# A change to a kernel

A Trainium2 kernel in raw Bass. Each change is traced through the code before it is run; then its result is given, and at the end why.

## The inputs

From the reference program:

~~~python
kernel_name = 'mk_conv_attn_hybrid_d4_conv_nchw512_r4_a5e32b'
~~~

The reference program's inputs, by name, type and shape:

~~~text
x: float32 [4, 128, 16, 16]
L0_conv_norm_gamma: float32 [128]
L0_conv_norm_beta: float32 [128]
L0_conv_wq: float32 [128, 128]
L0_conv_bq: float32 [128]
L0_conv_wk: float32 [128, 128]
L0_conv_bk: float32 [128]
L0_conv_wv: float32 [128, 128]
L0_conv_bv: float32 [128]
L0_conv_wp: float32 [128, 128]
L0_conv_bp: float32 [128]
L1_conv_squeeze_w: float32 [16, 128]
L1_conv_squeeze_b: float32 [16]
L1_conv_expand1x1_w: float32 [64, 16]
L1_conv_expand1x1_b: float32 [64]
L1_conv_expand3x3_w: float32 [64, 16, 3, 3]
L1_conv_expand3x3_b: float32 [64]
L2_attn_Wq: float32 [128, 128]
L2_attn_Wk: float32 [128, 128]
L2_attn_Wv: float32 [128, 128]
L2_attn_Wo: float32 [128, 128]
L2_ffn_weight: float32 [128, 128]
L2_ffn_bias: float32 [128]
L3_attn_W_K: float32 [8, 16, 128]
L3_attn_W_Q: float32 [8, 16, 128]
L3_attn_W_V: float32 [8, 16, 128]
L3_attn_W_O: float32 [128, 128]
L3_ffn_W_router: float32 [128, 8]
L3_ffn_W1: float32 [8, 128, 512]
L3_ffn_b1: float32 [8, 512]
L3_ffn_W2: float32 [8, 512, 128]
L3_ffn_b2: float32 [8, 128]
~~~

## The kernel

This version passes the check below. Parts that the changes do not touch are left out, as marked.

~~~python
from contextlib import ExitStack
import concourse.bass as bass
from concourse import mybir
ALU = mybir.AluOpType
ACT = mybir.ActivationFunctionType
AX = mybir.AxisListType
F32 = mybir.dt.float32
BF16 = mybir.dt.bfloat16
F32R = mybir.dt.float32r
U32 = mybir.dt.uint32
C = 128
B, HH, WW = 4, 16, 16
LANES = 2
T = HH * WW
TT = T // 128
NT = B * TT
# ... lines 17 to 22 left out
E, HID = 8, 512
HC = HID // 128
UNITS = 6
TOK = B * T
BLOCKS = 2 * E
RING = 4
PIECES = 4
NEG = -1e30
ROUND = 1.5 * 2.0 ** 23
WIDTHS = dict(
# ... lines 33 to 39 stand in the diff
for _name, _width in WIDTHS.items():
    AT[_name] = _at
    _at += _width
PACKED = _at
FIRST = AT["wq"]
EARLY = AT["aq"]
GAMMA, BETA, BQ, BK, BV, BP, BSQ, BCONV = range(8)
def build(nc, x, packed, w1, w2, routes, out):
    with ExitStack() as ctx:
        attention_memory = ExitStack()
        def sb(name, shape, dt=F32, scope=ctx):
            return scope.enter_context(nc.sbuf_tensor(name, shape, dt))
        def each(name, shape, dt=F32, n=B, scope=ctx):
            return [sb(f"{name}{i}", shape, dt, scope) for i in range(n)]
        def sem(name):
            return ctx.enter_context(nc.semaphore(name))
        def sems(name, n=B):
            return [sem(f"{name}{i}") for i in range(n)]
        bank = [ctx.enter_context(nc.psum_tensor(f"bank{i}", [128, 512], F32)) for i in range(8)]
        two = [bank[4 * (n % 2) + 2 * (n // 2):][:2] for n in range(B)]
        lane = [bank[4 * (n % 2):][:4] for n in range(B)]
        h_bank = [lane[0][0], lane[0][1], lane[1][0], lane[1][1]]
        y_bank = [lane[0][3], lane[1][3]]
        r_bank = [h_bank[HC - 1], lane[0][2]]
        pk = sb("pk", [128, PACKED])
        def const(name, lo=0, hi=None):
            return pk[:, AT[name] + lo:AT[name] + (WIDTHS[name] if hi is None else hi)]
        def vec(i):
            return pk[:, AT["vecs"] + i:AT["vecs"] + i + 1]
        ident = const("ident")
        ident_bf = const("ident_bf").bitcast(BF16)
        neghalf = sb("neghalf", [128, B])
        idle_work = sb("idle_work", [128, 512], BF16)
        bq_scaled = sb("bq_scaled", [128, 1])
        w_fold = sb("w_fold", [128, 128])
        b_fold = sb("b_fold", [128, 1])
        w_sum = sb("w_sum", [128, 2])
# ... lines 77 to 82 stand in the diff
        gsq = sb("gsq", [128, B])
        gve = sb("gve", [128, B])
        grstd = sb("grstd", [128, B])
        ga = sb("ga", [128, B])
        gb = sb("gb", [128, B])
        stats = each("stats", [128, TT, 9])
        mv = each("mv", [128, TT, 2])
        rstd = each("rstd", [128, TT])
# ... lines 91 to 93 left out
        t = each("t", [128, TT, 128])
        ht = each("ht", [128, TT, 128])
        hT = each("hT", [128, T])
        fy = each("fy", [128, TT, 128], n=2)
        fz = each("fz", [128, TT, 128], n=2)
        vh = each("vh", [128, TT, 2 * (HG * HP + HD)])
        lg = sb("lg", [128, NT, E])
        top = sb("top", [128, NT, 8])
        topi = sb("topi", [128, NT, 8], U32)
        topf = sb("topf", [128, NT, 2])
        gap = sb("gap", [128, NT])
        den = sb("den", [128, NT])
        gate = sb("gate", [128, NT, 2])
        oneh = sb("oneh", [128, NT, E])
# ... lines 108 to 132 left out
        rb = each("rb", [128, TT, HEADS, HD], n=2, scope=attention_memory)
        rT = each("rT", [128, T], n=2, scope=attention_memory)
        attnT = each("attnT", [128, TT, 128], n=2, scope=attention_memory)
# ... lines 136 to 139 left out
        hb = each("hb", [128, HC, 512], n=2)
        hhi = each("hhi", [128, HC, 512], F32R, n=2)
        hlo = each("hlo", [128, HC, 512], F32R, n=2)
        sb("outputs_of_attention", [128, 3 * 1024])
        yc = each("yc", [128, 512], n=2)
        comb_b = each("comb_b", [128, 512], n=RING)
        combT = sb("combT", [E, TOK])
        group_in = sem("group_in")
        consts_in, consts2_in, out_stored = (sem(n) for n in ("consts_in", "consts2_in", "out_stored"))
        x_in = sems("x_in")
        idle_work_ready = sem("idle_work_ready")
        w_in = sems("w_in", 2)
# ... lines 152 to 157 stand in the diff
            fold_full, fold_ready, x1_ready = (sem(n) for n in (
                "qk_full", "v_full", "qk_ready", "v_ready", "s0_full", "max0_ready", "exp0_done", "p0_ready",
# ... lines 160 to 167 stand in the diff
        kM_ready, kM2_ready, av_ready = (sems(n, LANES) for n in ("kM_ready", "kM2_ready", "av_ready"))
        mixed, rb_ready, rT_full, rT_ready, attn_ready, wo_full, t_ready = (
            sems(n, LANES) for n in ("mixed", "rb_ready", "rT_full", "rT_ready", "attn_ready", "wo_full", "t_ready"))
        unseen_zeroed = sems("unseen_zeroed")
        s_full, max_ready, exp_done, pT_full, pT_ready = (
            sems(n) for n in ("s_full", "max_ready", "exp_done", "pT_full", "pT_ready"))
        ffn_full, ffn_copied, quantized, ffn_step, x3_ready = (
            sems(n, LANES) for n in ("ffn_full", "ffn_copied", "quantized", "ffn_step", "x3_ready"))
        lg_full, lg_ready = (sems(n, LANES) for n in ("lg_full", "lg_ready"))
        xlo_ready = sem("xlo_ready")
        gap_ready, exp_gap, comb_ready, combT_full, combT_ready, routes_stored = (
            sem(n) for n in ("gap_ready", "exp_gap", "comb_ready", "combT_full", "combT_ready", "routes_stored"))
        comb_in = sems("comb_in", RING)
        w_upper, w_ready = sem("w_upper"), sem("w_ready")
        h_full, h_ready, hlo_ready = sem("h_full"), sem("h_ready"), sem("hlo_ready")
        hhi_ready = [sem("hhi_even_ready"), sem("hhi_odd_ready")]
        y_full, yc_ready, acc_ready = sem("y_full"), sem("yc_ready"), sem("acc_ready")
        A_WQ, A_WK, A_WV, A_WO = ([const(f"{layer}{n}") for layer in "ac"] for n in "qkvo")
        A_MASK = [[const(f"{kind}{i}").bitcast(BF16) for i in range(TT)] for kind in ("band", "causal")]
        PAIRS = ((0, 1), (2, 3))
        LANE_NORMS = ((0, 0), (0, 1), (1, 0), (2, 0), (1, 1), (2, 1), (3, 0), (3, 1))
        LAST_NORM, LAST_ROUTES = 2, 6
# ... lines 190 to 195 stand in the diff
            return (a, n - LANES) if n >= LANES else (a - 1, n + LANES)
        def later(a, n):
            return (a, n + LANES) if n < LANES else (a + 1, n - LANES)
        def norm_bank(j, n):
            return (two[n][0], lane[n][2], lane[n][0], lane[n][2])[j]
        def logits_at(n):
            return lane[n][2][:, 0:TT * E]
# ... lines 203 to 227 left out
        def tiles(ap):
            return ap.rearrange("q (i c) -> q i c", i=TT)
        block = ctx.enter_context(nc.Block())
        @block.sync
        def _(sp):
            for n in range(B - 1):
                sp.dma_start(xs[n][:, :], x[n]).then_inc(x_in[n], 16)
            sp.dma_start(pk[:, FIRST:EARLY], packed[:, FIRST:EARLY]).then_inc(consts_in, 16)
            sp.dma_start(pk[:, EARLY:PACKED], packed[:, EARLY:PACKED]).then_inc(consts2_in, 16)
# ... lines 237 to 251 left out
            for h in range(2):
# ... lines 253 to 256 left out
                for blk in range(h * E, (h + 1) * E):
# ... lines 258 to 260 left out
                sp.wait_ge(acc_ready, h * E + E)
# ... lines 262 to 267 left out
        def _(pool):
            G = nc.gpsimd
            G.memset(neghalf[:, :], -0.5).then_inc(pool_pre, 1)
            for n in range(B):
                G.memset(stats[n][:, :, 6:8], 0.0)
                G.memset(stats[n][:, :, 8:9], 128 * 1e-5)
                G.memset(spad[n][:, :, :], 0.0).then_inc(pool_pre, 1)
                G.memset(vh[n][:, :, :], 0.0).then_inc(pool_pre, 1)
            pool.wait_ge(pool_pre, 1 + 2 * B)
# ... lines 277 to 284 stand in the diff
                y, z = fy[l], fz[l]
                G.tensor_tensor(z[:, :, :], z[:, :, :], y[:, :, :], ALU.subtract).then_inc(ffn_step[l], 1)
                pool.wait_ge(ffn_step[l], 2 * done + 1)
                G.tensor_tensor(z[:, :, :], z[:, :, :], y[:, :, :], ALU.add).then_inc(ffn_step[l], 1)
                pool.wait_ge(ffn_step[l], 2 * done + 2)
                G.tensor_tensor(t[n][:, :, :], t[n][:, :, :], z[:, :, :], ALU.add).then_inc(x3_ready[l], 1)
            def lower_tokens(n):
                cols = slice(n * T, (n + 1) * T)
                pool.wait_ge(lnT_ready[n % 2], normed(3, n))
                G.tensor_tensor(xlo[:, cols], hT[n][:, :], xhi[:, cols].bitcast(F32), ALU.subtract
                                ).then_inc(xlo_ready, 1)
            def masked_keys(a, n):
                pool.wait_ge(k_parts_ready[n % 2], passed(a, n) + 1)
                for h in range(HG, HEADS):
                    last = G.tensor_scalar(kM[n % 2][:, h, :], k_parts[n % 2][:, h // HG, :].bitcast(F32),
                                           const("headmask", h, h + 1), 1.0, ALU.mult, ALU.mult)
                last.then_inc(kM2_ready[n % 2], 1)
            for j in range(2):
                for p, ns in enumerate(PAIRS):
                    pool.wait_ge(ve_ready, 2 * j + p + 1)
                    of = slice(ns[0], ns[-1] + 1)
                    G.tensor_tensor(grstd[:, of], gve[:, of], neghalf[:, of], ALU.pow).then_inc(rstd_ready, 1)
            def zero_unseen(n):
                pool.wait_ge(pT0_full, n + 1)
                G.memset(prob[n][:, 0:2, :].rearrange("q b (h k) -> q (b h) k", k=T)[:, :, 0:BAND_FROM], 0.0
                         ).then_inc(unseen_zeroed[n], 1)
            def split_weights(e, i):
# ... lines 312 to 316 left out
                G.tensor_copy(w_hi[e][:, layer, cols], w_raw[e % 2][:, layer, cols]).then_inc(w_upper, 1)
                pool.wait_ge(w_upper, e * PIECES + i + 1)
                G.tensor_tensor(w_lo[e][:, layer, cols], w_raw[e % 2][:, layer, cols],
                                w_hi[e][:, layer, cols].bitcast(F32), ALU.subtract).then_inc(w_ready, 1)
                pool.wait_ge(w_ready, e * PIECES + i + 1)
            def binarized_weight():
                pool.wait_ge(w_mean_read, 1)
                fw = const("fw")
                G.tensor_scalar(w_less[:, :], fw, w_mean[:, 0:1], 1.0, ALU.is_lt, ALU.mult).then_inc(w_eff_step, 1)
                G.tensor_scalar(w_eff[:, :], fw, w_mean[:, 0:1], 1.0, ALU.is_gt, ALU.mult).then_inc(w_eff_step, 1)
                pool.wait_ge(w_eff_step, 2)
                G.tensor_tensor(w_eff[:, :], w_eff[:, :], w_less[:, :], ALU.subtract).then_inc(w_eff_step, 1)
                pool.wait_ge(w_eff_step, 3)
                G.tensor_tensor(w_eff[:, :], w_eff[:, :], fw, ALU.subtract).then_inc(w_eff_step, 1)
                pool.wait_ge(w_eff_step, 4)
                G.tensor_tensor(w_eff[:, :], w_eff[:, :], fw, ALU.add).then_inc(w_eff_step, 1)
                pool.wait_ge(w_eff_step, 5)
                G.tensor_scalar(w_eff[:, :], w_eff[:, :], w_mean[:, 1:2], 1.0, ALU.mult, ALU.mult
                                ).then_inc(w_eff_ready, 1)
            for n in range(B):
                zero_unseen(n)
            power(0, 0)
            power(0, 1)
            power(0, 2)
# ... lines 341 to 347 stand in the diff
            split_weights(0, 2)
            split_weights(0, 3)
            split_weights(1, 0)
# ... lines 351 to 353 left out
            split_weights(2, 0)
            split_weights(2, 1)
            masked_keys(0, 2)
# ... lines 357 to 388 stand in the diff
            masked_keys(1, 2)
            power(3, 1)
            power(3, 0)
            after_norm(3, 0)
            after_norm(3, 1)
# ... lines 394 to 415 left out
        def _(act):
            act.dma_start(pk[:, 0:FIRST], packed[:, 0:FIRST]).then_inc(group_in, 16)
            act.dma_start(xs[B - 1][:, :], x[B - 1]).then_inc(x_in[B - 1], 16)
            act.wait_ge(group_in, 16)
            nc.scalar.activation(bq_scaled[:, :], vec(BQ), ACT.Copy, scale=float(C) ** -0.5).then_inc(act_pre, 1)
            act.wait_ge(act_pre, 1)
            act.wait_ge(pool_pre, 1 + 2 * B)
            def copy(dst, src, scale=1.0):
                return nc.scalar.activation(dst, src, ACT.Copy, scale=scale)
            def turned(j, n):
                act.wait_ge(lnT_full[n % 2], normed(j, n))
                if j == 3:
                    copy(xhi[:, n * T:(n + 1) * T], norm_bank(j, n)[:, 0:T])
# ... lines 429 to 434 stand in the diff
                     ).then_inc(k_hi_ready[n % 2], 1)
            def upper_queries(a, n):
                act.wait_ge(aq_full[n % 2], passed(a, n) + 1)
                if passed(a, n):
                    b, m = earlier(a, n)
                    act.wait_ge(s_full[m], (b + 1) * UNITS)
                copy(q_hi[n % 2][:, :, :], lane[n][0][:, :].rearrange("r (g t) -> r g t", g=2), float(HD) ** -0.5
                     ).then_inc(q_hi_ready[n % 2], 1)
            def masked_keys(a, n, pair):
                act.wait_ge(k_parts_ready[n % 2], passed(a, n) + 1)
                for h in unit_heads(n, 2 * pair):
                    last = copy(kM[n % 2][:, h, :], k_parts[n % 2][:, 0, :].bitcast(F32),
                                const("headmask", h, h + 1))
# ... lines 448 to 461 left out
            def probs_turned(a, n, u):
                act.wait_ge(pT_full[n], a * UNITS + u + 1)
                if u >= 2:
                    act.wait_ge(mixed[n % 2], passed(a, n) * UNITS + u - 1)
                copy(probT[n][:, u % 2, :], lane[n][2][:, :]).then_inc(pT_ready[n], 1)
# ... lines 467 to 470 left out
            def turn_routes(h):
                act.wait_ge(combT_full, h + 1)
                copy(combT[:, h * 512:(h + 1) * 512], r_bank[h][0:E, :]).then_inc(combT_ready, 1)
            def hidden(blk, chunks=range(HC)):
# ... lines 475 to 477 left out
                for j in chunks:
                    act.wait_ge(h_full, blk * HC + j + 1)
# ... lines 480 to 485 left out
            def inverse_sums_turned(a, n):
                act.wait_ge(rT_full[n % 2], passed(a, n) + 1)
                copy(rT[n % 2][:, :], lane[n][2][:, 0:T]).then_inc(rT_ready[n % 2], 1)
            def first_queries(n):
                act.wait_ge(qk_full, n + 1)
                nc.scalar.activation(q[n][:, :], two[n][0][:, 0:T], ACT.Identity, bias=bq_scaled[:, :],
                                     scale=float(C) ** -0.5).then_inc(qk_ready, 1)
# ... lines 493 to 503 left out
            def first_probs_turned(n):
                act.wait_ge(pT0_full, n + 1)
                copy(probT[n][:, 0, :], two[n][1][:, :]).then_inc(pT0_ready, 1)
# ... lines 507 to 511 left out
            def squeezed(n):
                act.wait_ge(sq_full, n + 1)
                for g in range(2):
                    last = nc.scalar.activation(
                        spad[n][32 * g:32 * g + 32, 1:HH + 1, 2 - g:2 - g + WW],
                        two[n][1][32 * g:32 * g + 32, 0:T].rearrange("c (y x) -> c y x", y=HH), ACT.Relu,
                        bias=vec(BSQ)[32 * g:32 * g + 32, :])
                last.then_inc(spad_ready, 1)
            def convolved(n):
                act.wait_ge(conv_full, n + 1)
                nc.scalar.activation(conv_out[n][:, :], two[n][0][:, 0:T], ACT.Relu, bias=vec(BCONV)
# ... lines 523 to 534 left out
            first_exps(2)
            first_probs_turned(0)
            first_probs_turned(1)
# ... lines 538 to 543 stand in the diff
            convolved(1)
            squeezed(2)
            squeezed(3)
# ... lines 547 to 571 left out
            exps(0, 1, 4)
            probs_turned(0, 1, 3)
            exps(0, 0, 5)
            upper_queries(0, 3)
            exps(0, 1, 5)
            upper_keys(0, 2)
            probs_turned(0, 0, 5)
            upper_keys(0, 3)
            probs_turned(0, 1, 5)
            inverse_sums_turned(0, 0)
            masked_keys(0, 3, 0)
            inverse_sums_turned(0, 1)
# ... lines 584 to 694 left out
        def _(pe):
            mm = nc.tensor.matmul
            def group_stats(j, p):
                pe.wait_ge(cs_ready, 2 * j + p + 1)
                ns = PAIRS[p]
# ... lines 700 to 706 stand in the diff
                if j == 2:
# ... lines 708 to 714 stand in the diff
                last.then_inc(lnT_full[n % 2], 1)
# ... lines 716 to 731 stand in the diff
                    pe.wait_ge(exp_done[m], (b + 1) * UNITS)
                for g in range(2):
                    last = mm(lane[n][1][:, g * T:(g + 1) * T], A_WK[a][:, g * 128:(g + 1) * 128], hT[n][:, :],
                              start=True, stop=True)
                last.then_inc(ak_full[n % 2], 1)
            def project_queries(a, n):
                pe.wait_ge(lnT_ready[n % 2], normed(2 * a, n))
                if passed(a, n):
                    b, m = earlier(a, n)
                    pe.wait_ge(exp_done[m], b * UNITS + UNITS - 1)
                for g in range(2):
                    last = mm(lane[n][0][:, g * T:(g + 1) * T], A_WQ[a][:, g * 128:(g + 1) * 128], hT[n][:, :],
                              start=True, stop=True)
# ... lines 745 to 750 stand in the diff
                last.then_inc(atv_full[n % 2], 1)
            def scores(a, n, u):
                if u == 0:
                    pe.wait_ge(q_lo_ready[n % 2], passed(a, n) + 1)
                if u in (0, 1):
                    pe.wait_ge(kM_ready[n % 2], 2 * passed(a, n) + u + 1)
                if u == SECOND_HALF:
                    pe.wait_ge(kM2_ready[n % 2], passed(a, n) + 1)
                if u == 1:
                    pe.wait_ge(av_ready[n % 2], passed(a, n) + 1)
# ... lines 761 to 765 left out
                dst = lane[n][u % 2][:, :].rearrange("q (h k) -> q h k", k=width)
                g = heads[0] // HG
                for part in (q_hi, q_lo):
                    mm(dst[:, :, keys], part[n % 2][:, g, i * 128:(i + 1) * 128],
                       kM[n % 2][:, heads[0]:heads[-1] + 1, keys],
                       start=(part is q_hi), stop=False, skip_group_check=True)
                seen = slice(128, T) if (a, i) == (1, 1) else keys
                dst = dst[:, :, seen]
                mask = A_MASK[a][i][:, seen].unsqueeze(1).to_broadcast(list(dst.shape))
                mm(dst, ident_bf, mask, start=False, stop=True, skip_group_check=True).then_inc(s_full[n], 1)
            def turn_probs(a, n, u):
# ... lines 777 to 780 left out
                elif p:
                    pe.wait_ge(t_ready[n % 2], p)
                if u == 1:
                    j = (0, 1, 1, 3)[p]
                    pe.wait_ge(lnT_ready[n % 2], normed(j, other(n)))
                    if j:
                        pe.wait_ge((ffn_copied if j == 1 else lg_ready)[n % 2], other(n) // 2 + 1)
# ... lines 788 to 791 left out
            def mix(a, ns, u):
                for n in ns:
# ... lines 794 to 799 left out
                    if u == 0 and not p:
                        pe.wait_ge(ln_ve[n % 2], normed(0, other(n)))
# ... lines 802 to 815 left out
            def turn_inverse_sums(a, n):
                pe.wait_ge(rb_ready[n % 2], passed(a, n) + 1)
# ... lines 818 to 822 left out
            def project_out(a, n):
                pe.wait_ge(attn_ready[n % 2], passed(a, n) + 1)
# ... lines 825 to 836 left out
            def hidden(blk, chunks=range(HC)):
# ... lines 838 to 843 left out
                for j in chunks:
                    if blk >= 1:
                        pe.wait_ge(h_ready, (blk - 1) * HC + j + 1)
                        if j % 2 == 0:
                            pe.wait_ge(hhi_ready[0], (blk - 1) * HC // 2 + j // 2 + 1)
# ... lines 849 to 855 left out
                    mm(h_bank[j][:, :], w_lo[e][:, 0, chunk], xhi[:, cols], start=False, stop=True).then_inc(h_full, 1)
            def down(blk, part=0, cols=slice(0, 512)):
# ... lines 858 to 860 left out
                for j in range(HC):
                    chunk = slice(j * 128, (j + 1) * 128)
                    pe.wait_ge(hhi_ready[j % 2], blk * HC // 2 + j // 2 + 1)
                    mm(sums, w_hi[e][:, 1, chunk], hhi[blk % 2][:, j, cols], start=(j == 0), stop=False)
                    mm(sums, w_lo[e][:, 1, chunk], hhi[blk % 2][:, j, cols], start=False, stop=False)
                    pe.wait_ge(hlo_ready, blk * HC + j + 1)
# ... lines 867 to 869 left out
            def keep_clock(free, times):
                for _ in range(times):
                    mm(free, idle_work[:, 0:128], idle_work[:, 0:free.shape[1]], start=True, stop=True)
            def first_project(n):
                pe.wait_ge(hn_ready, n + 1)
                mm(two[n][0][:, 0:T], const("wq"), hn[n][:, :], start=True, stop=True)
                mm(two[n][0][:, T:2 * T], const("wk"), hn[n][:, :], start=True, stop=True).then_inc(qk_full, 1)
# ... lines 877 to 888 left out
            def first_turn(n):
                pe.wait_ge(p0_ready, n + 1)
                pe.wait_ge(v_ready, n + 1)
                for kt in range(TT):
                    for i in range(TT):
                        last = nc.tensor.transpose(
                            two[n][1][:, kt * T + i * 128:kt * T + (i + 1) * 128],
                            prob[n][:, 0, i * T + kt * 128:i * T + (kt + 1) * 128], ident)
                last.then_inc(pT0_full, 1)
            def first_mix(n):
                pe.wait_ge(pT0_ready, n + 1)
                for kt in range(TT):
                    last = mm(two[n][0][:, 0:T], v0[n][:, kt * 128:(kt + 1) * 128],
                              probT[n][:, 0, kt * T:(kt + 1) * T], start=(kt == 0), stop=(kt == TT - 1))
                last.then_inc(av0_full, 1)
            def fold():
                mm(two[1][1][:, 0:128], const("wv"), const("wp"), start=True, stop=True)
                mm(two[1][1][:, 128:129], const("wp"), vec(BV), start=True, stop=True).then_inc(fold_full, 1)
            def turn_tokens(n):
                pe.wait_ge(x2_ready, n + 1)
                for i in range(TT):
                    last = nc.tensor.transpose(two[n][1][:, i * 128:(i + 1) * 128],
                                               x1[n][:, i * 128:(i + 1) * 128], ident)
# ... lines 912 to 921 stand in the diff
                last.then_inc(conv_full, 1)
            def weight_means():
                pe.wait_ge(w_sums_ready, 1)
                mm(two[0][1][:, 8:10], const("mean"), w_sum[:, :], start=True, stop=True).then_inc(w_means_ready, 1)
            rest_a = two[3][1][:, :]
            rest_b = two[0][0][:, :]
            pe.wait_ge(idle_work_ready, 1)
            keep_clock(rest_a, 8)
            pe.wait_ge(group_in, 16)
            group_stats(0, 0)
            keep_clock(rest_a, 5)
            group_stats(0, 1)
            keep_clock(rest_a, 1)
# ... lines 935 to 951 left out
            first_mix(1)
            first_turn(2)
            weight_means()
# ... lines 955 to 962 stand in the diff
            convolve(0)
            convolve(1)
            squeeze(2)
# ... lines 966 to 1004 left out
            scores(0, 1, 5)
            turn_probs(0, 1, 3)
            turn_probs(0, 0, 4)
            project_queries(0, 3)
            turn_probs(0, 1, 4)
            project_keys(0, 2)
            turn_probs(0, 0, 5)
            mix(0, PAIRS[0], 3)
            project_keys(0, 3)
            turn_probs(0, 1, 5)
            turn_inverse_sums(0, 0)
# ... lines 1016 to 1175 left out
        def _(dve):
# ... lines 1177 to 1187 left out
            def first_stats(j, n, src):
                if j == 0:
                    dve.wait_ge(x_in[n], 16)
                else:
                    dve.wait_ge(x1_ready, n + 1)
                done[n] = mark(V.bn_stats(stats[n][:, 0, 0:6], src[n][:, :]))
            def group_moments(j, p):
# ... lines 1195 to 1201 left out
                V.tensor_tensor(cmv[:, of, 1], cmv[:, of, 1], csq[:, of], ALU.add).then_inc(cs_ready, 1)
# ... lines 1203 to 1210 left out
            def norm_variance(ns):
# ... lines 1212 to 1216 left out
                for n in ns:
# ... lines 1218 to 1220 left out
                    last.then_inc(ln_ve[n % 2], 1)
            def norm(j, n):
                dve.wait_ge(ln_rstd[n % 2], normed(j, n))
                for i in range(TT):
                    last = V.tensor_scalar(ht[n][:, i, :], t[n][:, i, :], mv[n][:, i, 0:1], rstd[n][:, i:i + 1],
                                           ALU.subtract, ALU.mult)
                last.then_inc(ln_h[n % 2], 1)
            def lower_keys(a, n):
                dve.wait_ge(k_hi_ready[n % 2], passed(a, n) + 1)
                low = k_parts[n % 2][64:128, :, :]
                V.tensor_tensor(low, lane[n][1][64:128, :].rearrange("r (g t) -> r g t", g=2), low.bitcast(F32),
                                ALU.subtract).then_inc(k_parts_ready[n % 2], 1)
            def lower_queries(a, n):
                dve.wait_ge(q_hi_ready[n % 2], passed(a, n) + 1)
                V.scalar_tensor_tensor(q_lo[n % 2][:, :, :], lane[n][0][:, :].rearrange("r (g t) -> r g t", g=2),
                                       float(HD) ** -0.5, q_hi[n % 2][:, :, :].bitcast(F32), ALU.mult, ALU.subtract
                                       ).then_inc(q_lo_ready[n % 2], 1)
            def masked_keys(a, n, pair):
                dve.wait_ge(k_parts_ready[n % 2], passed(a, n) + 1)
# ... lines 1240 to 1242 left out
                V.tensor_tensor(kM[n % 2][:, heads, :],
                                k_parts[n % 2][:, 0:1, :].bitcast(F32).to_broadcast(shape),
                                const("headmask")[:, heads].unsqueeze(2).to_broadcast(shape), ALU.mult
# ... lines 1246 to 1251 stand in the diff
            def largest(a, n, u):
                dve.wait_ge(s_full[n], a * UNITS + u + 1)
                heads = unit_heads(n, u)
                V.tensor_reduce(negmax[n][:, unit_query(u), heads[0]:heads[-1] + 1],
                                lane[n][u % 2][:, :].rearrange("q (h k) -> q h k", h=len(heads))[:, :, unit_keys(a, u)],
# ... lines 1257 to 1269 left out
            def gates(h):
                of = slice(h * NT // 2, (h + 1) * NT // 2)
                shape = [128, NT // 2, E]
                def wide(ap):
                    return ap.unsqueeze(2).to_broadcast(shape)
                iota = const("iota").unsqueeze(1).to_broadcast(shape)
# ... lines 1276 to 1278 left out
                step(V.tensor_tensor(gate[:, of, 1], gap[:, of], gate[:, of, 0], ALU.mult))
                V.tensor_tensor(comb[:, of, :], iota, wide(topf[:, of, 0]), ALU.is_equal)
                step(V.tensor_tensor(oneh[:, of, :], iota, wide(topf[:, of, 1]), ALU.is_equal))
                V.tensor_tensor(comb[:, of, :], comb[:, of, :], wide(gate[:, of, 0]), ALU.mult)
                step(V.tensor_tensor(oneh[:, of, :], oneh[:, of, :], wide(gate[:, of, 1]), ALU.mult))
                V.tensor_tensor(comb[:, of, :], comb[:, of, :], oneh[:, of, :], ALU.add).then_inc(comb_ready, 1)
            def split_hidden(blk, chunks=range(HC)):
# ... lines 1286 to 1290 left out
                for j in chunks:
                    dve.wait_ge(h_ready, blk * HC + j + 1)
                    if j % 2 == 1:
                        V.tensor_copy(hhi[blk % 2][:, j, :], hb[blk % 2][:, j, :]).then_inc(hhi_ready[1], 1)
                    dve.wait_ge(hhi_ready[j % 2], blk * HC // 2 + j // 2 + 1)
                    V.tensor_tensor(hlo[blk % 2][:, j, :], hb[blk % 2][:, j, :], hhi[blk % 2][:, j, :].bitcast(F32),
                                    ALU.subtract).then_inc(hlo_ready, 1)
            def copy_probs(a, n, u):
                dve.wait_ge(pT_full[n], a * UNITS + u + 1)
                if u >= 2:
                    dve.wait_ge(mixed[n % 2], passed(a, n) * UNITS + u - 1)
# ... lines 1302 to 1309 stand in the diff
            def inverse_sums(a, n):
                dve.wait_ge(exp_done[n], (a + 1) * UNITS)
                step(V.reciprocal(rinv[n][:, :, :], sums[n][:, :, :]))
                V.tensor_copy(rb[n % 2][:, :, :, :], rinv[n][:, :, :].unsqueeze(3).to_broadcast([128, TT, HEADS, HD])
                              ).then_inc(rb_ready[n % 2], 1)
            def normalize(a, n):
                dve.wait_ge(rT_ready[n % 2], passed(a, n) + 1)
                dve.wait_ge(mixed[n % 2], (passed(a, n) + 1) * UNITS)
                V.tensor_tensor(attnT[n % 2][:, :, :], lane[n][3][:, 0:T].rearrange("d (n q) -> d n q", n=TT),
                                rT[n % 2][:, :].rearrange("d (n q) -> d n q", n=TT), ALU.mult).then_inc(attn_ready[n % 2], 1)
            def add_attention(a, n):
                l, p = n % 2, passed(a, n)
                dve.wait_ge(wo_full[l], p + 1)
                V.tensor_tensor(t[n][:, :, :], tiles(lane[n][2][:, 0:T]), t[n][:, :, :], ALU.add
                                ).then_inc(t_ready[l], 1)
                dve.wait_ge(t_ready[l], p + 1)
            def quantize(n):
                dve.wait_ge(ffn_copied[n % 2], n // 2 + 1)
                y, z = fy[n % 2], fz[n % 2]
                step(V.tensor_scalar(z[:, :, :], y[:, :, :], -1.0, 1.0, ALU.max, ALU.min))
                step(V.tensor_scalar(z[:, :, :], z[:, :, :], 7.0, ROUND, ALU.mult, ALU.add))
                V.tensor_scalar(z[:, :, :], z[:, :, :], ROUND, 1.0 / 7.0,
                                ALU.subtract, ALU.mult).then_inc(quantized[n % 2], 1)
            def logits(n):
                dve.wait_ge(lg_full[n % 2], n // 2 + 1)
                V.tensor_copy(lg[:, n * TT:(n + 1) * TT, :],
                              logits_at(n).rearrange("q (i e) -> q i e", i=TT)).then_inc(lg_ready[n % 2], 1)
# ... lines 1337 to 1344 left out
            def normed_input(n):
                dve.wait_ge(dve_step, done[n])
                V.tensor_scalar(hn[n][:, :], xs[n][:, :], ga[:, n:n + 1], gb[:, n:n + 1],
                                ALU.mult, ALU.subtract).then_inc(hn_ready, 1)
            def first_values(n):
                dve.wait_ge(v_full, n + 1)
                V.tensor_copy(v0[n][:, :], two[n][1][:, 0:T]).then_inc(v_ready, 1)
# ... lines 1352 to 1362 left out
            def first_residual(n):
                dve.wait_ge(av0_full, n + 1)
                V.scalar_tensor_tensor(x1[n][:, :], two[n][0][:, 0:T], b_fold[:, :], xs[n][:, :], ALU.add, ALU.add
                                       ).then_inc(x1_ready, 1)
            def normed_residual(n):
                dve.wait_ge(rstd_ready, 2 + n // 2 + 1)
                V.tensor_scalar(hn[n][:, :], x1[n][:, :], gmv[:, n, 0:1], grstd[:, n:n + 1],
                                ALU.subtract, ALU.mult).then_inc(hn_ready, 1)
# ... lines 1371 to 1375 left out
            def weight_means():
                dve.wait_ge(w_means_ready, 1)
                V.tensor_copy(w_mean[:, :], two[0][1][:, 8:10]).then_inc(w_mean_read, 1)
            def squeezed(n):
# ... lines 1380 to 1382 left out
                V.tensor_scalar(spad[n][64:96, 1:HH + 1, 0:WW],
                                two[n][1][64:96, 0:T].rearrange("c (y x) -> c y x", y=HH), vec(BSQ)[64:96, :], 0.0,
                                ALU.add, ALU.max).then_inc(spad2_ready, 1)
            def second_residual(n):
                dve.wait_ge(conv_ready, n + 1)
                V.tensor_tensor(x1[n][:, :], x1[n][:, :], conv_out[n][:, :], ALU.add).then_inc(x2_ready, 1)
# ... lines 1389 to 1450 left out
            norm(0, 0)
            second_residual(3)
            norm(0, 1)
# ... lines 1454 to 1464 left out
            largest(0, 1, 0)
            largest(0, 1, 1)
            largest(0, 0, 1)
# ... lines 1468 to 1475 stand in the diff
            largest(0, 0, 4)
            largest(0, 1, 4)
            copy_probs(0, 0, 2)
# ... lines 1479 to 1495 left out
            largest(0, 3, 0)
            add_attention(0, 1)
            copy_values(0, 3)
# ... lines 1499 to 1509 stand in the diff
            quantize(1)
            add_bias(0)
            largest(0, 2, 3)
            quantize(0)
            largest(0, 3, 4)
            largest(0, 3, 5)
            quantized_variance(1)
# ... lines 1517 to 1524 stand in the diff
            inverse_sums(0, 2)
            lower_keys(1, 1)
# ... lines 1527 to 1535 left out
            largest(1, 1, 0)
            add_attention(0, 3)
            add_attention(0, 2)
# ... lines 1539 to 1549 stand in the diff
            quantize(3)
            largest(1, 1, 4)
            add_bias(2)
            largest(1, 0, 3)
            quantize(2)
            quantized_variance(3)
            largest(1, 1, 5)
# ... lines 1557 to 1565 stand in the diff
            lower_keys(1, 3)
            lower_keys(1, 2)
            masked_keys(1, 2, 0)
# ... lines 1569 to 1582 left out
            norm(3, 1)
# ... lines 1584 to 1586 left out
            norm(3, 0)
# ... lines 1588 to 1609 left out
            def weigh(blk, cols=slice(0, 512), part=0):
                dve.wait_ge(y_full, blk + 1 + part)
                dve.wait_ge(comb_in[blk % RING], 16 * (blk // RING + 1))
                V.scalar_tensor_tensor(yc[blk % 2][:, cols], y_bank[(blk + part) % 2][:, cols],
                                       const("b2", blk % E, blk % E + 1), comb_b[blk % RING][:, cols],
                                       ALU.add, ALU.mult).then_inc(yc_ready, 1)
            def add_up(blk, cols=slice(0, 512), weighed=0):
                dve.wait_ge(yc_ready, weighed or blk + 1)
                h = blk // E
                if blk % E == 0:
                    for l in range(LANES):
                        dve.wait_ge(lnT_ready[l], normed(3, 2 * h + l))
                sums_at = acc[:, h * 512 + cols.start:h * 512 + cols.stop]
                V.tensor_tensor(sums_at, sums_at, yc[blk % 2][:, cols], ALU.add).then_inc(acc_ready, 1)
# ... lines 1624 to 1646 left out
def kernel(**inputs):
# ... lines 1648 to 1669 left out
    qi = np.arange(128)[:, None]
    ki = np.arange(256)[None, :]
    def bf16_pairs(v):
        bits = v.astype(f32).view(np.uint32)
        return ((bits + 0x7FFF + ((bits >> 16) & 1)) >> 16).astype(np.uint16).view(f32)
    def mask(valid):
        return bf16_pairs(np.where(valid, 0.0, NEG))
    band = [(ki <= qi + 128 * i) & (ki > qi + 128 * i - 64) for i in range(2)]
    causal = [ki <= qi + 128 * i for i in range(2)]
    ch = np.arange(128)
    parts = dict(
        group=(ch[:, None] // 4 == ch[None, :] // 4).astype(f32) * f32(0.25), vecs=vecs,
        wq=a["L0_conv_wq"].T, wk=a["L0_conv_wk"].T, wv=a["L0_conv_wv"],
        ident=np.eye(128, dtype=f32), wp=a["L0_conv_wp"].T,
        squeeze=squeeze, conv=conv.reshape(128, 384),
        aq=twice(a["L2_attn_Wq"].T), ak=twice(a["L2_attn_Wk"].T), av=a["L2_attn_Wv"].T,
        ao=paired_rows(a["L2_attn_Wo"].T),
        ident_bf=bf16_pairs(np.eye(128)), band0=mask(band[0][:, 0:128]), band1=mask(band[1]),
        fw=a["L2_ffn_weight"], fb=np.tile(a["L2_ffn_bias"][None, :], (128, 2)),
        mean=np.full((128, 128), 1.0 / C / C, f32),
        cq=twice(a["L3_attn_W_Q"].reshape(128, 128).T), ck=twice(a["L3_attn_W_K"].reshape(128, 128).T),
# ... lines 1691 to 1696 stand in the diff
    assert list(parts) == list(WIDTHS)
    packed = np.concatenate([np.ascontiguousarray(parts[n]) for n in parts], axis=1)
    arrays = {
        "x": np.ascontiguousarray(a["x"].reshape(B, C, T)), "packed": packed,
        "w1": np.ascontiguousarray(a["L3_ffn_W1"]), "w2": np.ascontiguousarray(a["L3_ffn_W2"]),
# ... lines 1702 to 1704 left out
    out = nc.dram_tensor("out", (B, C, T), F32, kind="ExternalOutput").ap()
    routes = nc.dram_tensor("routes", (E, TOK), F32, kind="Internal").ap()
    build(nc, *ins, routes, out)
    r = run_bass_kernel_spmd(nc, [arrays], core_ids=[0])
    return r.results[0]["out"].reshape(B, C, HH, WW)
~~~

## The check

Each version is built for the chip and then run in the instruction-level simulator with its race detector on. The run must end, and the outputs must be finite and agree with the reference within bounds. A version can fail by a data race, a semaphore race, a deadlock, NaN or inf, wrong values, a read of memory that it has not written, or a refusal by the build. The simulator fills memory that was never written with NaN and refuses most reads of bytes that still belong to an earlier tile.

## Change 1, to the kernel above

~~~diff
--- before.py
+++ after.py
@@ -33,7 +33,7 @@
     group=128, vecs=8, wq=128, wk=128, wv=128, ident=128, wp=128, squeeze=96, conv=3 * 128,
     aq=256, ak=256, av=128, ao=128, ident_bf=64, band0=64, band1=128, fw=128, fb=256, mean=128,
     cq=256, ck=256, cv=128, co=128, causal0=64, causal1=128, headmask=8, router=8,
-    iota=8, b1=E * HC, b2=E,
+    centre=128, iota=8, b1=E * HC, b2=E,
 )
 AT = {}
 _at = 0
@@ -77,6 +77,7 @@
         w_mean = sb("w_mean", [128, 2])
         w_less = sb("w_less", [128, 128])
         w_eff = sb("w_eff", [128, 128])
+        w_eff_centred = sb("w_eff_centred", [128, 128])
         cmv = sb("cmv", [128, B, 2])
         csq = sb("csq", [128, B])
         gmv = sb("gmv", [128, B, 2])
@@ -152,6 +153,8 @@
         dve_step, pool_pre, act_pre = sem("dve_step"), sem("pool_pre"), sem("act_pre")
         w_sums_ready, w_means_ready, w_eff_ready = sem("w_sums_ready"), sem("w_means_ready"), sem("w_eff_ready")
         w_mean_read, w_eff_step = sem("w_mean_read"), sem("w_eff_step")
+        centre_full, centred, w_eff_centred_ready = (
+            sem(n) for n in ("centre_full", "centred", "w_eff_centred_ready"))
         cs_ready, gs_ready, ve_ready, rstd_ready, hn_ready = (
             sem(n) for n in ("cs_ready", "gs_ready", "ve_ready", "rstd_ready", "hn_ready"))
         qk_full, v_full, qk_ready, v_ready, s0_full, max0_ready, exp0_done, p0_ready, pT0_full, pT0_ready, av0_full, \
@@ -160,8 +163,8 @@
                 "pT0_full", "pT0_ready", "av0_full", "fold_full", "fold_ready", "x1_ready"))
         sq_full, spad_ready, spad2_ready, conv_full, conv_ready, x2_ready, tok_full = (
             sem(n) for n in ("sq_full", "spad_ready", "spad2_ready", "conv_full", "conv_ready", "x2_ready", "tok_full"))
-        ln_ve, ln_rstd, ln_h, lnT_full, lnT_ready = (
-            sems(n, LANES) for n in ("ln_ve", "ln_rstd", "ln_h", "lnT_full", "lnT_ready"))
+        ln_ve, ln_rstd, ln_h, ln_diag, lnT_full, lnT_ready = (
+            sems(n, LANES) for n in ("ln_ve", "ln_rstd", "ln_h", "ln_diag", "lnT_full", "lnT_ready"))
         ak_full, aq_full, k_hi_ready, q_hi_ready, k_parts_ready, q_lo_ready, atv_full = (
             sems(n, LANES) for n in (
                 "ak_full", "aq_full", "k_hi_ready", "q_hi_ready", "k_parts_ready", "q_lo_ready", "atv_full"))
@@ -190,6 +193,13 @@
         LAST_PARTS = (slice(0, 384), slice(384, 512))
         def normed(j, n):
             return LANE_NORMS.index((j, n // LANES)) + 1
+        FFN_WEIGHT_BESIDE = (0, 2)
+        NORMED_HERE = ((0, 0), (3, 0), (3, 1))
+        SCALED_IN_TURN = ((0, 1), (2, 0), (2, 1))
+        def written(j, n):
+            return NORMED_HERE.index((j, n // LANES)) + 1
+        def scaled(j, n):
+            return SCALED_IN_TURN.index((j, n // LANES)) + 1
         def passed(a, n):
             return a * (B // LANES) + n // LANES
         def earlier(a, n):
@@ -277,8 +287,13 @@
             def power(j, n):
                 pool.wait_ge(ln_ve[n % 2], normed(j, n))
                 G.tensor_tensor(rstd[n][:, :], mv[n][:, :, 1], neghalf[:, 0:TT], ALU.pow).then_inc(ln_rstd[n % 2], 1)
+            def scales(j, n):
+                pool.wait_ge(ln_rstd[n % 2], normed(j, n))
+                for i in range(TT):
+                    last = G.tensor_scalar(ht[n][:, i, :], ident, rstd[n][:, i:i + 1], 1.0, ALU.mult, ALU.mult)
+                last.then_inc(ln_diag[n % 2], 1)
             def after_norm(j, n):
-                pool.wait_ge(ln_h[n % 2], normed(j, n))
+                pool.wait_ge(ln_h[n % 2], written(j, n))
             def add_quantized(n):
                 l, done = n % 2, n // 2
                 pool.wait_ge(quantized[l], done + 1)
@@ -341,7 +356,8 @@
             power(0, 3)
             masked_keys(0, 0)
             masked_keys(0, 1)
-            after_norm(0, 3)
+            scales(0, 2)
+            scales(0, 3)
             binarized_weight()
             split_weights(0, 0)
             split_weights(0, 1)
@@ -357,32 +373,28 @@
             masked_keys(0, 3)
             power(1, 1)
             power(1, 0)
-            after_norm(1, 0)
-            after_norm(1, 1)
             split_weights(2, 2)
             split_weights(2, 3)
             add_quantized(1)
             add_quantized(0)
             power(2, 1)
+            scales(2, 1)
             power(2, 0)
-            after_norm(2, 0)
-            after_norm(2, 1)
+            scales(2, 0)
             split_weights(3, 0)
             split_weights(3, 1)
             masked_keys(1, 1)
             masked_keys(1, 0)
             power(1, 3)
             power(1, 2)
-            after_norm(1, 2)
-            after_norm(1, 3)
             split_weights(3, 2)
             split_weights(3, 3)
             add_quantized(3)
             add_quantized(2)
             power(2, 3)
+            scales(2, 3)
             power(2, 2)
-            after_norm(2, 2)
-            after_norm(2, 3)
+            scales(2, 2)
             split_weights(4, 0)
             split_weights(4, 1)
             masked_keys(1, 3)
@@ -429,6 +441,14 @@
                 if j == 3:
                     copy(acc[:, n * T:(n + 1) * T], norm_bank(j, n)[:, T:2 * T])
                 copy(hT[n][:, :], norm_bank(j, n)[:, 0:T]).then_inc(lnT_ready[n % 2], 1)
+            def centred_weights():
+                act.wait_ge(centre_full, 1)
+                copy(pk[:, AT["aq"]:AT["av"]], two[0][0][:, :]).then_inc(centred, 1)
+                act.wait_ge(centre_full, 2)
+                copy(pk[:, AT["cq"]:AT["cv"]], two[1][0][:, :]).then_inc(centred, 1)
+                act.wait_ge(centre_full, 3)
+                copy(const("av"), two[3][1][:, 0:128])
+                copy(const("cv"), two[3][1][:, 128:256]).then_inc(centred, 1)
             def upper_keys(a, n):
                 act.wait_ge(ak_full[n % 2], passed(a, n) + 1)
                 copy(k_parts[n % 2][:, :, :], lane[n][1][:, :].rearrange("r (g t) -> r g t", g=2)
@@ -538,6 +558,7 @@
             first_exps(3)
             first_probs_turned(2)
             first_probs_turned(3)
+            centred_weights()
             squeezed(0)
             squeezed(1)
             convolved(0)
@@ -700,7 +721,12 @@
                 mm(two[ns[0]][1][:, 0:4], const("group"), cmv[:, ns[0]:ns[-1] + 1, :],
                    start=True, stop=True).then_inc(gs_ready, 1)
             def turn(j, n):
-                pe.wait_ge(ln_h[n % 2], normed(j, n))
+                if j == 1:
+                    pe.wait_ge(t_ready[n % 2], passed(0, n) + 1)
+                elif (j, n // 2) in SCALED_IN_TURN:
+                    pe.wait_ge(ln_diag[n % 2], scaled(j, n))
+                else:
+                    pe.wait_ge(ln_h[n % 2], written(j, n))
                 if (j, n // 2) in ((0, 1), (1, 0), (1, 1), (3, 0)):
                     b, m = {0: (0, n - 2), 1: later(0, n), 3: (1, n + 2)}[j]
                     pe.wait_ge(pT_ready[m], b * UNITS + 1)
@@ -708,7 +734,13 @@
                     b, m = earlier(1, n)
                     pe.wait_ge(exp_done[m], b * UNITS + UNITS - 1)
                 for i in range(TT):
-                    last = nc.tensor.transpose(norm_bank(j, n)[:, i * 128:(i + 1) * 128], ht[n][:, i, :], ident)
+                    dst = norm_bank(j, n)[:, i * 128:(i + 1) * 128]
+                    if j == 1:
+                        last = nc.tensor.transpose(dst, t[n][:, i, :], ident)
+                    elif (j, n // 2) in SCALED_IN_TURN:
+                        last = mm(dst, t[n][:, i, :], ht[n][:, i, :], start=True, stop=True)
+                    else:
+                        last = nc.tensor.transpose(dst, ht[n][:, i, :], ident)
                     if j == 3:
                         last = nc.tensor.transpose(norm_bank(j, n)[:, T + i * 128:T + (i + 1) * 128], t[n][:, i, :],
                                                    ident)
@@ -716,16 +748,28 @@
             def product(j, n):
                 pe.wait_ge(lnT_ready[n % 2], normed(j, n))
                 if j == 1:
-                    pe.wait_ge(w_eff_ready, 1)
+                    pe.wait_ge(w_eff_centred_ready, 1)
                 for i in range(TT):
                     if j == 1:
                         last = mm(lane[n][2][:, T + i * 128:T + (i + 1) * 128], hT[n][:, i * 128:(i + 1) * 128],
-                                  w_eff[:, :], start=True, stop=True)
+                                  w_eff_centred[:, :], start=True, stop=True)
                     else:
                         last = mm(logits_at(n)[:, i * E:(i + 1) * E], hT[n][:, i * 128:(i + 1) * 128],
                                   const("router"), start=True, stop=True)
                 last.then_inc((ffn_full if j == 1 else lg_full)[n % 2], 1)
+            def centre_first():
+                pe.wait_ge(x1_ready, 1)
+                mm(two[0][0][:, :], const("centre"), pk[:, AT["aq"]:AT["av"]], start=True, stop=True
+                   ).then_inc(centre_full, 1)
+            def centre_rest():
+                pe.wait_ge(x1_ready, 2)
+                mm(two[1][0][:, :], const("centre"), pk[:, AT["cq"]:AT["cv"]], start=True, stop=True
+                   ).then_inc(centre_full, 1)
+                mm(two[3][1][:, 0:128], const("centre"), const("av"), start=True, stop=True)
+                mm(two[3][1][:, 128:256], const("centre"), const("cv"), start=True, stop=True
+                   ).then_inc(centre_full, 1)
             def project_keys(a, n):
+                pe.wait_ge(centred, 3)
                 pe.wait_ge(lnT_ready[n % 2], normed(2 * a, n))
                 if passed(a, n):
                     b, m = earlier(a, n)
@@ -745,6 +789,9 @@
                 last.then_inc(aq_full[n % 2], 1)
             def values(a, n):
                 pe.wait_ge(k_parts_ready[n % 2], passed(a, n) + 1)
+                if (a, n) == FFN_WEIGHT_BESIDE:
+                    pe.wait_ge(w_eff_ready, 1)
+                    mm(lane[n][1][:, T:T + 128], const("centre"), w_eff[:, :], start=True, stop=True)
                 for i in range(TT):
                     last = mm(lane[n][1][:, i * 128:(i + 1) * 128], hT[n][:, i * 128:(i + 1) * 128], A_WV[a],
                               start=True, stop=True)
@@ -912,10 +959,14 @@
                 last.then_inc(tok_full, 1)
             def squeeze(n):
                 pe.wait_ge(hn_ready, B + n + 1)
+                if n == 3:
+                    pe.wait_ge(centred, 3)
                 mm(two[n][1][0:96, 0:T], const("squeeze"), hn[n][:, :], start=True, stop=True).then_inc(sq_full, 1)
             def convolve(n):
                 pe.wait_ge(spad_ready, n + 1)
                 pe.wait_ge(spad2_ready, n + 1)
+                if n < 2:
+                    pe.wait_ge(centred, n + 1)
                 for dy in range(3):
                     last = mm(two[n][0][:, 0:T], const("conv")[0:96, dy * 128:(dy + 1) * 128],
                               spad[n][:, dy:dy + HH, 1:1 + WW], start=(dy == 0), stop=(dy == 2))
@@ -955,8 +1006,9 @@
             first_turn(3)
             first_mix(2)
             first_mix(3)
+            centre_first()
             group_stats(1, 0)
-            keep_clock(rest_a, 6)
+            centre_rest()
             squeeze(0)
             group_stats(1, 1)
             squeeze(1)
@@ -1246,6 +1298,8 @@
                                 ).then_inc(kM_ready[n % 2], 1)
             def copy_values(a, n):
                 dve.wait_ge(atv_full[n % 2], passed(a, n) + 1)
+                if (a, n) == FFN_WEIGHT_BESIDE:
+                    V.tensor_copy(w_eff_centred[:, :], lane[n][1][:, T:T + 128]).then_inc(w_eff_centred_ready, 1)
                 halves = vh[n][:, :, :].rearrange("k t (g x) -> k (t g) x", g=2)[:, :, 0:HG * HP]
                 V.tensor_copy(halves.rearrange("k s (r p) -> k s r p", p=HP)[:, :, :, 0:HD],
                               lane[n][1][:, 0:T].rearrange("k (s r d) -> k s r d", r=HG, d=HD)).then_inc(av_ready[n % 2], 1)
@@ -1302,8 +1356,12 @@
                 V.tensor_copy(probT[n][:, u % 2, :], lane[n][2][:, :]).then_inc(pT_ready[n], 1)
             def add_bias(n):
                 dve.wait_ge(ffn_full[n % 2], n // 2 + 1)
-                V.tensor_tensor(fy[n % 2][:, :, :], tiles(lane[n][2][:, T:2 * T]), tiles(const("fb")),
-                                ALU.add).then_inc(ffn_copied[n % 2], 1)
+                dve.wait_ge(ln_rstd[n % 2], normed(1, n))
+                for i in range(TT):
+                    last = V.scalar_tensor_tensor(
+                        fy[n % 2][:, i, :], lane[n][2][:, T + i * 128:T + (i + 1) * 128], rstd[n][:, i:i + 1],
+                        const("fb", i * 128, (i + 1) * 128), ALU.mult, ALU.add)
+                last.then_inc(ffn_copied[n % 2], 1)
             def quantized_variance(n):
                 dve.wait_ge(x3_ready[n % 2], n // 2 + 1)
                 norm_variance([n])
@@ -1468,8 +1526,6 @@
             copy_probs(0, 0, 0)
             largest(0, 0, 2)
             copy_probs(0, 1, 0)
-            norm(0, 2)
-            norm(0, 3)
             largest(0, 1, 2)
             largest(0, 1, 3)
             largest(0, 0, 3)
@@ -1499,11 +1555,9 @@
             norm_variance([1])
             add_attention(0, 0)
             largest(0, 3, 1)
-            norm(1, 1)
             norm_variance([0])
             largest(0, 2, 1)
             largest(0, 2, 2)
-            norm(1, 0)
             largest(0, 3, 2)
             add_bias(1)
             largest(0, 3, 3)
@@ -1517,8 +1571,6 @@
             largest(0, 2, 4)
             largest(0, 2, 5)
             quantized_variance(0)
-            norm(2, 1)
-            norm(2, 0)
             copy_probs(0, 3, 4)
             inverse_sums(0, 3)
             copy_probs(0, 2, 4)
@@ -1539,11 +1591,9 @@
             norm_variance([3])
             copy_values(1, 0)
             largest(1, 1, 1)
-            norm(1, 3)
             norm_variance([2])
             largest(1, 0, 1)
             largest(1, 1, 2)
-            norm(1, 2)
             largest(1, 0, 2)
             add_bias(3)
             largest(1, 1, 3)
@@ -1557,9 +1607,7 @@
             largest(1, 0, 4)
             largest(1, 0, 5)
             quantized_variance(2)
-            norm(2, 3)
             copy_probs(1, 1, 4)
-            norm(2, 2)
             inverse_sums(1, 1)
             copy_probs(1, 0, 4)
             inverse_sums(1, 0)
@@ -1691,6 +1739,7 @@
         cv=a["L3_attn_W_V"].reshape(128, 128).T, co=paired_rows(a["L3_attn_W_O"].T),
         causal0=mask(causal[0][:, 0:128]), causal1=mask(causal[1]),
         headmask=(ch[:, None] % 64 // HD == np.arange(HEADS)[None, :] % HG).astype(f32), router=a["L3_ffn_W_router"],
+        centre=(np.eye(128) - 1.0 / C).astype(f32),
         iota=np.tile(np.arange(8, dtype=f32)[None, :], (128, 1)),
         b1=a["L3_ffn_b1"].reshape(E * HC, 128).T, b2=a["L3_ffn_b2"].T,
     )
~~~

### Trace

1. Hunks in order.
- `WIDTHS` gains `centre=128` between `router` and `iota`; `pk` grows 512 B per partition.
- New `w_eff_centred` [128,128] (512 B); new semaphores `centre_full`, `centred`, `w_eff_centred_ready`, `ln_diag[2]`.
- `written` and `scaled` index the `ln_h` and `ln_diag` counts.
- Pool: `scales` writes diag(rstd) into `ht[n]`; the `after_norm` calls for j=0,1,2 go.
- ACT: `centred_weights` rewrites aq/ak, cq/ck, av, cv inside `pk`.
- PE: `turn` has three forms; `product` reads `w_eff_centred`; `centre_first` and `centre_rest` use banks 0, 4, 7; `values(0,2)` adds a matmul; waits added in `project_keys`, `squeeze`, `convolve`; one `keep_clock` goes.
- DVE: `copy_values(0,2)` adds a copy; `add_bias` scales by rstd; ten `norm` calls go.
- Host: `centre` = I − 1/C.

2. Layout and algebra. `parts` has headmask, router, centre, iota, matching `WIDTHS`, so the assert holds. aq+ak and cq+ck are 512 columns each, one full fp32 bank. Does each form give the layer norm? For (0,2): `mm(dst, t[n][:, i, :], ht[n][:, i, :])` is t.T @ diag(rstd), channel by token, scaled but not centred. The projections then use centre.T @ W; centre is symmetric, so the mean goes. (0,0) is already centred, and centring twice changes nothing. For j=1, t.T @ (centre @ w_eff) is unscaled, and `add_bias` multiplies by `rstd[n][:, i:i + 1]`, per token partition, before adding fb. j=3 keeps the full norm, and `router` is untouched. The algebra closes.

3. Counts, lane 0. `ln_h` is raised by norm(0,0), norm(3,0), norm(3,2): 1, 2, 3, equal to `written`. `ln_diag` is raised by scales (0,2), (2,0), (2,2): 1, 2, 3, equal to `scaled`. Lane 1 has (0,3), (2,1), (2,3). `t_ready` rises for (0,0), (0,2), (1,0), (1,2); `passed(0, n) + 1` is 1 then 2. `after_norm(3,0)` asks for 2. All reachable and exact.

4. Is `const("centre")` loaded before PE reads it? It lies in the `consts2_in` DMA. `weight_means()` precedes `centre_first()` on PE and waits for `w_sums_ready`; it reads `mean`, from that same DMA. The PE or DVE wait itself is left out, but that earlier read already has to be ordered after the whole DMA's count.

5. Banks for centring. `two[0][0]` is bank 0, `two[1][0]` bank 4, `two[3][1]` bank 7. Bank 0's last reader is `first_residual(0)`, which raises `x1_ready` to 1, the value waited for; bank 4's is residual 1, waited at 2. Bank 7 held `first_turn(3)`, read by ACT; `first_mix(3)` waited for `pT0_ready` 4 before. Next writers: convolve(0) waits `centred` 1, convolve(1) waits 2, squeeze(3) waits 3. group_stats touches banks 1 and 3. Whether a `keep_clock(rest_a, ...)` stands between squeeze(2) and squeeze(3) is in lines left out.

6. ACT blocks in `centred_weights` until `centre_full` is 3. PE needs for that x1_ready 2 and group_stats(1,0), whose `cs_ready` comes from DVE. In the earlier order ACT went straight from `first_probs_turned(3)` to squeezed(0), which needs x1 itself; nothing later on ACT feeds the x1 that `first_residual` writes. No cycle.

7. `project_queries` has no `centred` wait. Could it read old aq? It waits for `lnT_ready`, raised by ACT's `turned`, and ACT issues squeezed(0) to squeezed(3), all after `centred_weights`, before its first `turned`: squeezed(3) is printed right after the early convolutions. The ACT queue is strict FIFO. Also squeeze(3) on PE observed `centred` 3. Closed.

8. Does `scales(0,2)` sit too late on Pool, behind masked_keys(0,0) and (0,1)? Those need k_parts of both samples. Formerly turn(0,2) needed norm(0,2), which DVE issued after `largest(0, 1, 1)` and `copy_probs(0, 1, 0)`; scores for both samples thus preceded turn(0,2) on PE. No cycle.

9. `product(1, n)` needs `w_eff_centred_ready`, fed by values(0,2) on PE and copy_values(0,2) on DVE. PE's order there is left out. It can be derived: `largest(0, 2, 1)` needs scores that wait for `av_ready` 2. No copy_values(0,2) stands from `largest(0, 3, 0)` to `largest(0, 2, 1)`, so it was before the old norm(1,1). The old turn(1,1) needed that norm, hence values(0,2) preceded product(1,1) on PE. The wait on `w_eff_ready` leads to Pool's `binarized_weight`, behind scales(0,2) and (0,3), which precede key projection for 2 and 3. Closed.

10. The extra matmul in values(0,2) writes bank 1 columns 256:384. `k_parts_ready` 2 means ACT and DVE have finished the keys there. The later `start=True` clears bits, not data, and nothing accumulates onto those columns. DVE copies them after `atv_full`; scores unit 1 waits for `av_ready`, carried by the next DVE copy.

11. Removed norms also carried waits. rstd[n]: `power(2,n)` overwrites what `add_bias(n)` reads; add_bias raises ffn_copied, quantize waits it, and quantized_variance raises `ln_ve` only later. mv[n]: quantized_variance rewrites what power(1,n) read; add_bias now waits `ln_rstd` normed(1,n). For mv[2] after power(0,2), the chain is ln_rstd, scales, ln_diag, PE, wo_full, add_attention. rstd is read by `scales` on the same partitions as `power`, behind its own `ln_rstd` wait.

12. t[n] now has more PE readers. turn(1,n) waits `t_ready`; add_quantized writes t only after lnT_ready, ffn_full, ffn_copied, quantized. For turn(0,2), the token copy to t is left out, but `mix` reuses bank 3 after, among others, `ln_ve` normed(0,2), so that copy, which reads the bank, is likely complete by ln_ve, before scales. turn(2,n) follows x3_ready, ln_ve, ln_rstd, ln_diag.

13. ht[n]: scales(2,0) overwrites what turn(0,0) read; x3 already depends on later PE products. norm(3,n) follows wo_full of layer 1, after turn(2,n). The earlier turn(1,n) writes bank `lane[n][2]`; add_attention's read is closed by t_ready, and the `pT_ready[m]` wait stays.

14. Legality. `scales` touches SBUF only, in the same tensor_scalar form as before. `add_bias` has one PSUM tensor input and SBUF for the rest. fp32 matmuls are at most 512 columns. Growth is 1 KiB, and the SBUF total cannot be formed.

15. Values. fp32 rounding moves slightly through centred weights and the un-normalised j=1 product. The rounding to sevenths could flip a rare element, a risk any fp32 ordering carries.

16. No fault found. The riskiest new access is bank 7's reuse for av/cv, closed by `pe.wait_ge(centred, 3)` in squeeze(3), apart from unseen lines; next is w_eff_centred, closed by `pe.wait_ge(w_eff_centred_ready, 1)`. The forecast is a pass, with numerics and space as what remains.

Verdict before the run: it passes the check (chance of passing: 87 in 100).

### Result

The version passed the check. It also gave the right result on a Trainium2 chip.

## Why change 1 passed

A near version failed with a data race:

~~~text
PsumBankConflict: PSUM bank conflict (core 0): Activation READ(bank7) and the earlier PE WRITE(bank7) both use PSUM bank 7, partitions 0-31, and nothing orders them: the earlier instruction is PE instruction #233 and engine Activation is only synchronized with PE instructions through #224.
Prior Instruction I-1475 :  PE Matmult out=[dt.float32@bank7_set:[[512, 32], [1, 128]]] in=[dt.float32@probT1_set+512:[[1024, 128], [1, 128]], dt.float32@vh1_set+128:[[576, 128], [1, 32]]] start_tensor_calc=False stop_tensor_calc=False tile_size=(128, 32) tile_position=(0, 0) 
[cut]
~~~

From that version to this one (the hunks that bear on the fault; 2 others are left out):

~~~diff
--- before.py
+++ after.py
@@ -449,7 +450,4 @@
                 copy(const("av"), two[3][1][:, 0:128])
                 copy(const("cv"), two[3][1][:, 128:256]).then_inc(centred, 1)
-            def centred_ffn_weight():
-                act.wait_ge(w_eff_full, 1)
-                copy(w_eff_centred[:, :], lane[1][3][:, T:T + 128]).then_inc(w_eff_centred_ready, 1)
             def upper_keys(a, n):
                 act.wait_ge(ak_full[n % 2], passed(a, n) + 1)
@@ -599,5 +597,4 @@
             exps(0, 1, 5)
             upper_keys(0, 2)
-            centred_ffn_weight()
             probs_turned(0, 0, 5)
             upper_keys(0, 3)
@@ -772,8 +769,4 @@
                 mm(two[3][1][:, 128:256], const("centre"), const("cv"), start=True, stop=True
                    ).then_inc(centre_full, 1)
-            def centre_ffn_weight():
-                pe.wait_ge(w_eff_ready, 1)
-                mm(lane[1][3][:, T:T + 128], const("centre"), w_eff[:, :], start=True, stop=True,
-                   skip_group_check=True).then_inc(w_eff_full, 1)
             def project_keys(a, n):
                 pe.wait_ge(centred, 3)
@@ -797,4 +790,7 @@
             def values(a, n):
                 pe.wait_ge(k_parts_ready[n % 2], passed(a, n) + 1)
+                if (a, n) == FFN_WEIGHT_BESIDE:
+                    pe.wait_ge(w_eff_ready, 1)
+                    mm(lane[n][1][:, T:T + 128], const("centre"), w_eff[:, :], start=True, stop=True)
                 for i in range(TT):
                     last = mm(lane[n][1][:, i * 128:(i + 1) * 128], hT[n][:, i * 128:(i + 1) * 128], A_WV[a],
@@ -1065,5 +1061,4 @@
             turn_probs(0, 1, 4)
             project_keys(0, 2)
-            centre_ffn_weight()
             turn_probs(0, 0, 5)
             mix(0, PAIRS[0], 3)
@@ -1304,4 +1299,6 @@
             def copy_values(a, n):
                 dve.wait_ge(atv_full[n % 2], passed(a, n) + 1)
+                if (a, n) == FFN_WEIGHT_BESIDE:
+                    V.tensor_copy(w_eff_centred[:, :], lane[n][1][:, T:T + 128]).then_inc(w_eff_centred_ready, 1)
                 halves = vh[n][:, :, :].rearrange("k t (g x) -> k (t g) x", g=2)[:, :, 0:HG * HP]
                 V.tensor_copy(halves.rearrange("k s (r p) -> k s r p", p=HP)[:, :, :, 0:HD],
~~~

The fragile place is where the centred FFN weight waits in PSUM to be copied out. Here `values` writes it to `lane[n][1][:, T:T + 128]`, for n = 2 bank 1, after `k_parts_ready` has closed the key reads. DVE copies it after `atv_full`. In `scores`, `if u == 1:` with `pe.wait_ge(av_ready[n % 2], passed(a, n) + 1)` holds PE off bank 1 until DVE has finished: `av_ready` rises on the copy that follows the weight's copy in DVE order.

The near version used `lane[1][3]`, bank 7. ACT read it after `w_eff_full`, but PE went on to `turn_probs(0, 0, 5)` and `mix(0, PAIRS[0], 3)` with no wait for that copy. The message names the unordered mix write: PE #233, with `probT1` and `vh1` as inputs, while ACT was synchronized only through #224. The offset 512 in `probT1` is the odd half, so unit 3 is likely. The mix writes other columns than 256:384, yet the pair still conflicts. The rule, from the message and the PSUM page of the Trainium skill, is that two engines may not use one bank and quadrant unordered, even at disjoint columns.

The trace in hindsight. The forecast was right. Step 10 decided it: bank 1, columns 256:384, closed by `k_parts_ready` 2, `atv_full` and `av_ready`. Step 9 supplied the missing order of `values(0, 2)` before `product` from the printed DVE calls.

One expression in step 2 is wrong: for j=1, `hT` holds t.T and is the stationary operand, so `product` computes t @ (centre @ w_eff), not t.T @ (centre @ w_eff). Its conclusion, a result with one token per partition that `rstd` can scale, holds. Recounted: ten removed `norm` calls, banks 0, 4 and 7, `scaled` 1, 2, 3, and 1 KiB of growth all hold.

Steps 4, 5 and 12 rested partly on left-out lines: the wait for the second constant load, a possible `keep_clock` on bank 7, and the token copy into `t`. The pass settles these for the simulator, along with the space and rounding doubts of steps 14 and 15; the chip run gave the right values. Step 16 ranked bank 7's early reuse riskiest, while the near failure concerned the FFN weight's bank.

To carry over. When a change parks a new matmul result in a PSUM bank that other work shares, find the next PE write to that bank and quadrant after the increment that the reader waits for, and check that it waits for the reader's copy, even when the columns are disjoint.
